# A change to a kernel

A Trainium2 kernel in raw Bass. Each change is traced through the code before it is run; then its result is given, and at the end why.

## The inputs

From the reference program:

~~~python
kernel_name = 'mk_adj_ffn_d2_adj_r2_27ba50'
~~~

The reference program's inputs, by name, type and shape:

~~~text
x: float32 [64, 128, 128]
adj: int32 [128, 128]
L0_gnn_W: float32 [8, 128, 16]
L0_gnn_a_src: float32 [8, 16]
L0_gnn_a_dst: float32 [8, 16]
L0_gnn_beta_tilde: float32 []
L0_gnn_W_out: float32 [128, 128]
L0_ffn_Wr: float32 [128, 8]
L0_ffn_W1s: float32 [128, 512]
L0_ffn_b1s: float32 [512]
L0_ffn_W2s: float32 [512, 128]
L0_ffn_b2s: float32 [128]
L0_ffn_W1p: float32 [8, 128, 512]
L0_ffn_b1p: float32 [8, 512]
L0_ffn_W2p: float32 [8, 512, 128]
L0_ffn_b2p: float32 [8, 128]
L1_gnn_mlp1_w: float32 [128, 256]
L1_gnn_mlp1_b: float32 [256]
L1_gnn_mlp2_w: float32 [256, 128]
L1_gnn_mlp2_b: float32 [128]
L1_gnn_W_fc: float32 [256, 256]
L1_gnn_a_fc: float32 [512, 1]
L1_gnn_W_hand: float32 [128, 128]
L1_gnn_a_hand: float32 [256, 1]
L1_ffn_attention_mask: float32 [8, 1, 1, 2048]
L1_ffn_wr: float32 [128, 1]
L1_ffn_br: float32 [1]
L1_ffn_w1: float32 [128, 512]
L1_ffn_b1: float32 [512]
L1_ffn_w2: float32 [512, 128]
L1_ffn_b2: float32 [128]
~~~

## The kernel

This version passes the check below. Parts that the changes do not touch are left out, as marked.

~~~python
from contextlib import ExitStack
import concourse.bass as bass
from concourse import mybir
F32 = mybir.dt.float32
F32R = mybir.dt.float32r
BF16 = mybir.dt.bfloat16
I32 = mybir.dt.int32
ALU = mybir.AluOpType
ACT = mybir.ActivationFunctionType
AX = mybir.AxisListType
P = 128
BATCHES, TOKENS, D = 64, 128, 128
GB = 4
GROUPS = BATCHES // GB
# ... lines 15 to 17 left out
EXPERTS = 8
# ... lines 19 to 26 left out
def wait(eng, sem, count):
    if isinstance(count, int) and count <= 0:
        return
    eng.wait_ge(sem, count)
# ... lines 31 to 67 left out
def setup_phase(nc, k, a):
    with ExitStack() as ctx:
        def sb(name, shape, dt=F32):
            return buffer(nc, ctx, name, shape, dt)
# ... lines 72 to 91 left out
        with nc.Block() as block:
# ... lines 93 to 106 left out
            def _(pool):
# ... lines 108 to 125 left out
                pool.memset(k.ones[:], 1.0).then_inc(ones_made, 1)
# ... lines 127 to 133 left out
            def _(act):
# ... lines 135 to 144 left out
                nc.scalar.activation(beta[:, 2:3], beta[:, 1:2], ACT.Exp, scale=-1.0).then_inc(act_s, 1)
                act.wait_ge(act_s, 2)
                act.wait_ge(ones_made, 1)
                nc.scalar.activation(beta[:, 3:4], beta[:, 2:3], ACT.Ln, bias=k.ones[:, 0:1]).then_inc(act_s, 1)
                act.wait_ge(dve_s, 4)
                nc.scalar.activation(logw[:], adj_f[:], ACT.Ln, bias=k.eps_prior[:]).then_inc(act_s, 1)
                act.wait_ge(dve_s, 9)
                nc.scalar.activation(m_ij[:], logw[:], ACT.Exp, bias=row_stat[:, 0:1]).then_inc(act_s, 1)
# ... lines 153 to 206 left out
def head_attention_phase(nc, k, a):
    with ExitStack() as ctx:
        def sb(name, shape, dt=F32):
            return buffer(nc, ctx, name, shape, dt)
# ... lines 211 to 272 left out
        def act_x_rstd(act, g, p):
            wait(act, s["var"], g + 1)
            nc.scalar.activation(lnv[:], mv[p][:, :, 1], ACT.Ln, bias=k.eps_ln[:]).then_inc(s["lnv_done"], 1)
            wait(act, s["lnv_done"], g + 1)
            nc.scalar.activation(rstd[p][:], lnv[:], ACT.Exp, scale=-0.5).then_inc(s["rstd_ok"], 1)
# ... lines 278 to 356 left out
        def act_y_exp(act, g, p):
            wait(act, s["pk_ok"], g + 1)
            wait(act, s["heads_ok"], (g - 1) * GB)
            nc.scalar.activation(bdg[p][:], pk[p][:], ACT.Exp).then_inc(s["bdg_ok"], 1)
        def pool_y_scale(pool, g, p):
# ... lines 362 to 365 left out
            pool.tensor_tensor(vp[:, :, VW:2 * VW], k.v17[p][:],
                               bdg[p][:, 1].unsqueeze(2).to_broadcast([P, HB, VW]), ALU.mult).then_inc(s["vp_ok"], 1)
# ... lines 368 to 371 left out
        def pool_y_res(pool, g, p):
            wait(pool, s["vh_ok"], g + 1)
            wait(pool, s["vm_ok"], g)
            pool.tensor_tensor(vres[:], vp[:], vb[p][:, 0], ALU.subtract).then_inc(s["vr_ok"], 1)
# ... lines 376 to 378 left out
        def pool_y_lo(pool, g, p):
            wait(pool, s["vm_ok"], g + 1)
            pool.tensor_tensor(vb[p][:, 2], vres[:], vb[p][:, 1], ALU.subtract).then_inc(s["vb_ok"], 1)
# ... lines 382 to 401 left out
        def pe_z_sums(pe, g, p, b):
# ... lines 403 to 410 left out
            pe.matmul(out[:, :, VW:2 * VW], k.neg_uT[:], k.v17[p][:, rows, :], start=False, stop=False,
                      skip_group_check=True)
# ... lines 413 to 427 left out
        def dve_z_heads(dve, g, b):
# ... lines 429 to 431 left out
            dve.tensor_tensor(heads[b % 2][:], out[:, :, 0:VW], leaked[b % 2][:], ALU.subtract)\
# ... lines 433 to 436 left out
        def pool_z_post(pool, g, p, b):
# ... lines 438 to 440 left out
            pool.tensor_tensor(hn[p][:, b, :].rearrange("p (h f) -> p h f", h=HEADS), heads[b % 2][:, :, 0:DH],
                               rdens[b % 2][:].unsqueeze(2).to_broadcast([P, HEADS, DH]), ALU.mult)\
# ... lines 443 to 454 left out
        def pe_w_project(pe, g, p):
            wait(pe, s["hT_ok"], g + 1)
            wait(pe, s["x_ok"], g)
            for b in range(GB):
                ins = pe.matmul(yy[:, b * P:(b + 1) * P], hT[:, b * P:(b + 1) * P], k.w_outT[:],
                                start=(b == 0), stop=(b == GB - 1), skip_group_check=True)
            ins.then_inc(s["y_ps"], 1)
        def dve_w_add(dve, g, p):
            wait(dve, s["y_ps"], g + 1)
            dve.scalar_tensor_tensor(xs(g), yy[:].rearrange("p (b d) -> p b d", b=GB), 1.0, xs(g),
                                     ALU.mult, ALU.add).then_inc(s["x_ok"], 1)
        def dve_r_stats(dve, g):
            wait(dve, s["x_ok"], g + 1)
# ... lines 468 to 470 left out
        def act_r_rstd(act, g):
            wait(act, s["var_r"], g + 1)
            nc.scalar.activation(lnv_r[:], mv_r[:, :, 1], ACT.Ln, bias=k.eps_ln[:]).then_inc(s["lnv_r"], 1)
            wait(act, s["lnv_r"], g + 1)
            nc.scalar.activation(rstd_r[:], lnv_r[:], ACT.Exp, scale=-0.5).then_inc(s["rstd_r"], 1)
# ... lines 476 to 479 left out
        def act_r_apply(act, g):
# ... lines 481 to 484 left out
            for b in range(GB):
                at = bass.ds(g * GB + b, 1)
                ins = nc.scalar.activation(xr[:, b:b + 1, :], k.x[:, at, :], ACT.Identity,
                                           scale=rstd_r[:, b:b + 1], bias=shift_r[:, b:b + 1])
# ... lines 489 to 506 left out
        def pe_l_logits(pe, g):
# ... lines 508 to 512 left out
            for b in range(GB):
                ins = pe.matmul(cc[:, LG + b * EXPERTS:LG + (b + 1) * EXPERTS], rT[:, b, :], k.w_router[:],
                                start=(b == 0), stop=(b == GB - 1), skip_group_check=True)
# ... lines 516 to 657 left out
        with nc.Block() as block:
            @block.sync
            def _(sp):
# ... lines 661 to 669 left out
                load_late(k.w_mlp2[:], a["L1_gnn_mlp2_w"].rearrange("(c p) n -> p c n", p=P))
                load_late(k.b_mlp1[:], a["L1_gnn_mlp1_b"].rearrange("(c p) -> p c", p=P))
                load_late(k.b_mlp2[:], a["L1_gnn_mlp2_b"].rearrange("(p o) -> p o", o=1))
# ... lines 673 to 676 left out
                load_late(k.b2_shared[:], a["L0_ffn_b2s"].partition_broadcast(P))
# ... lines 678 to 714 left out
def persistent(nc, ctx):
    def sb(name, shape, dt=F32):
        return buffer(nc, ctx, name, shape, dt)
# ... lines 718 to 720 left out
    k.ones = sb("ones", [P, P])
# ... lines 722 to 725 left out
    k.neg_one = sb("neg_one", [P, 1])
# ... lines 727 to 730 left out
    k.w_mlp2 = sb("w_mlp2", [P, 2, D])
    k.fold_a1, k.fold_a2 = sb("fold_a1", [P, 2, 256]), sb("fold_a2", [P, 2, P])
    k.b_mlp1 = sb("b_mlp1", [P, 2])
    k.b_mlp2 = sb("b_mlp2", [P, 1])
# ... lines 735 to 738 left out
    k.b2_shared = sb("b2_shared", [P, D])
# ... lines 740 to 761 left out
    def sb(name, shape, dt=F32):
        return buffer(nc, ctx, name, shape, dt)
# ... lines 764 to 769 left out
    def sb(name, shape, dt=F32):
        return buffer(nc, ctx, name, shape, dt)
# ... lines 772 to 779 left out
F, FC = 512, 4
# ... lines 781 to 800 left out
def experts_phase(nc, k, a):
    with ExitStack() as ctx:
        def sb(name, shape, dt=F32):
            return buffer(nc, ctx, name, shape, dt)
# ... lines 805 to 816 left out
        first, second, both = sb("r_first", BE), sb("r_second", BE), sb("r_both", BE, BF16)
# ... lines 818 to 829 left out
        earlier, upto = sb("r_earlier", EE), sb("r_upto", EE)
# ... lines 831 to 860 left out
        counts = ps("r_counts", [P, 512])
# ... lines 862 to 864 left out
        s = {n: sem("m_" + n) for n in (
            "iota", "d", "slots", "keys", "marks", "table", "tot_ps", "pre_ps", "key_ps", "tab_ps", "arrived",
            "swh_ok", "sxh_ok", "sxl_ok", "sh_ps", "sh_ok", "sy_ps", "sy_read", "fold",
            "tp_ps", "xh_ok", "xT_ok", "wh_ok", "wl_ok", "h_ps", "h_ok", "y_ps", "y_ok")}
        rows_kept = sem("m_rows_kept")
        scattered = [sem(f"m_scattered{p}") for p in range(2)]
        early = [sem(f"m_early{c}") for c in range(TOPK)]
# ... lines 872 to 877 stand in the diff
        def pe_counts(pe):
            pe.wait_ge(s["d"], 10)
            for e in range(EXPERTS):
                pe.matmul(counts[0:BATCHES, e:e + 1], both[:, :, e], ones_b[:, 0:1], start=(e == 0),
                          stop=(e == EXPERTS - 1), skip_group_check=True)
            pe.matmul(prefix[:], tri_b[:], both[:].rearrange("p b e -> p (b e)"), start=True, stop=False,
                      skip_group_check=True).then_inc(s["tot_ps"], 1)
        def pe_prefix(pe):
            pe.wait_ge(s["d"], 12)
            pe.matmul(prefix[:], ones_b[0:BATCHES, :], prefix_rhs[:].rearrange("p b e -> p (b e)"),
                      start=False, stop=True, skip_group_check=True)
            pe.matmul(counts[:, 128:128 + (CHUNKS - 1) * EXPERTS].rearrange("p (c e) -> p c e", e=EXPERTS),
                      ones_b[0:BATCHES, :], prefix_rhs[:, CHUNK:BATCHES:CHUNK, :], start=True, stop=False,
                      skip_group_check=True)
            pe.matmul(counts[:, 64:64 + EXPERTS], ones_b[0:BATCHES, :], tot_bf[:], start=False, stop=True,
                      skip_group_check=True).then_inc(s["pre_ps"], 1)
        def pe_keys(pe):
            pe.wait_ge(s["keys"], 1)
            pe.matmul(counts[0:J, 256:256 + J * EXPERTS], k.ones[0:J, 0:J], key_diag[:].rearrange("p n e -> p (n e)"),
                      start=True, stop=True, skip_group_check=True).then_inc(s["key_ps"], 1)
# ... lines 898 to 903 stand in the diff
            ins.then_inc(s["tab_ps"], 1)
        def pe_shared_up(pe, g):
            if g >= SPLIT:
# ... lines 907 to 918 left out
        def pe_shared_down(pe, g, p):
            wait(pe, s["sy_read"], g - 1)
            for c in range(FC):
                wait(pe, s["sh_ok"], g * FC + c + 1)
                for b in range(GB):
                    ins = pe.matmul(yp[p][:, b * P:(b + 1) * P], s_hT[p][:, c, b * P:(b + 1) * P],
                                    k.w2_shared[:, c, :], start=(c == 0 and b == 0), stop=(c == FC - 1),
                                    skip_group_check=True)
# ... lines 927 to 932 left out
        def dve_shared_low(dve, g):
            wait(dve, s["sxh_ok"], g - SPLIT + 1)
            dve.tensor_tensor(xl[g % 2][:], group_of(k.xnT, g), xh[g % 2][:].bitcast(F32), ALU.subtract)\
                .then_inc(s["sxl_ok"], 1)
        def act_shared_gelu(act, g, p):
            wait(act, s["sy_ps"], g - 1)
            for c in range(FC):
                wait(act, s["sh_ps"], g * FC + c + 1)
                nc.scalar.activation(s_hT[p][:, c, :], hp[:, c, :], ACT.Gelu, bias=k.b1_shared[:, c:c + 1])\
                    .then_inc(s["sh_ok"], 1)
        def dve_shared_add(dve, g, p):
            wait(dve, s["sy_ps"], g + 1)
            xg = k.x[:, bass.ds(g * GB, GB), :]
            dve.scalar_tensor_tensor(xg, yp[p][:].rearrange("p (b d) -> p b d", b=GB), 1.0, xg, ALU.mult, ALU.add)\
# ... lines 947 to 972 left out
        def dve_xT(dve, i, q):
# ... lines 974 to 978 left out
            dve.tensor_tensor(xl[q % 2][:, 0:TILE], tp[:, 0:TILE], xh[q % 2][:, 0:TILE].bitcast(F32), ALU.subtract)\
# ... lines 980 to 985 left out
        def dve_w_low(dve, i, q):
            t = i * U + q
            wait(dve, s["wh_ok"], t + 1)
            dve.tensor_tensor(wl[q % 2][:], wt[q][:, 0:F], wh[q % 2][:].bitcast(F32), ALU.subtract)\
# ... lines 990 to 1002 left out
        def act_gelu(act, i, q):
# ... lines 1004 to 1007 left out
            for c in range(FC):
                wait(act, s["h_ps"], t * FC + c + 1)
                nc.scalar.activation(hT[q % 2][:, c, :], hp[:, c, 0:TILE], ACT.Gelu,
                                     bias=wt[q][:, F + c:F + c + 1]).then_inc(s["h_ok"], 1)
        def pe_down(pe, i, q):
# ... lines 1013 to 1017 left out
            for c in range(FC):
                wait(pe, s["h_ok"], t * FC + c + 1)
                w2 = k.w2_experts[:, bass.ds(e, 1), c * D:(c + 1) * D]
                for h in range(H):
                    ins = pe.matmul(yp[q % 2][:, h * D:(h + 1) * D], hT[q % 2][:, c, h * P:(h + 1) * P], w2,
                                    start=(c == 0 and h == 0), stop=(c == FC - 1), skip_group_check=True)
            ins.then_inc(s["y_ps"], 1)
        def dve_bias(dve, i, q):
# ... lines 1026 to 1028 left out
            dve.tensor_tensor(yt[q], yp[q % 2][:, 0:H * D].rearrange("p (h d) -> p h d", h=H),
                              wt[q][:, F + FC:FETCHED].unsqueeze(1).to_broadcast([P, H, D]), ALU.add)\
# ... lines 1031 to 1054 left out
        with nc.Block() as block:
            @block.sync
            def _(sp):
# ... lines 1058 to 1065 left out
                sp.wait_ge(s["table"], 1)
# ... lines 1067 to 1081 left out
            def _(pool):
# ... lines 1083 to 1099 left out
                pool.tensor_copy(ones_b[:], k.ones[:]).then_inc(s["iota"], 1)
# ... lines 1101 to 1115 left out
                pool.wait_ge(s["table"], 1)
                for n in range(TOPK * CHUNK * EC):
                    b, c = n // TOPK, n % TOPK
                    if n % (TOPK * CHUNK) == 0:
# ... lines 1120 to 1122 left out
                        pool.tensor_tensor(gather_fence[:, at:at + 1], k.ones[:, 0:1], k.ones[:, 0:1], ALU.mult)
# ... lines 1124 to 1147 left out
            def _(pe):
# ... lines 1149 to 1173 left out
                pe.wait_ge(s["table"], 1)
# ... lines 1175 to 1180 left out
            def _(dve):
# ... lines 1182 to 1191 left out
                e_of = em8[:].unsqueeze(1).to_broadcast(BE)
# ... lines 1193 to 1199 left out
                dve.tensor_tensor(k.weights[:, 1], top[:, 1], top[:, 0], ALU.subtract)
# ... lines 1201 to 1205 left out
                dve.tensor_tensor(earlier[:], em8[:].unsqueeze(2).to_broadcast(EE), em8[:].unsqueeze(1).to_broadcast(EE),
                                  ALU.is_gt)
                dve.wait_ge(s["swh_ok"], 1)
                dve.tensor_tensor(wl[0][:], k.w1_shared[:], wh[0][:].bitcast(F32), ALU.subtract)
# ... lines 1210 to 1212 left out
                dve.tensor_copy(tot_bf[:], counts[0:BATCHES, 0:EXPERTS])
                chain(dve.tensor_copy(tot_b[:], counts[0:BATCHES, 0:EXPERTS]))
                chain(dve.tensor_tensor(prefix_rhs[:],
                                        k.tri[0:BATCHES, 0:BATCHES].unsqueeze(2)
                                        .to_broadcast([BATCHES, BATCHES, EXPERTS]),
                                        tot_b[:].unsqueeze(1).to_broadcast([BATCHES, BATCHES, EXPERTS]),
                                        ALU.mult))
                dve.wait_ge(s["pre_ps"], 1)
                chain(dve.tensor_copy(total[:], counts[:, 64:64 + EXPERTS]))
                fold(dve.tensor_tensor(over[:], total[:].unsqueeze(2).to_broadcast(OV),
                                       k256[:].unsqueeze(1).to_broadcast(OV), ALU.is_gt))
                chain(dve.tensor_reduce(n_tiles[:], over[:], AX.X, ALU.add))
                fold(dve.tensor_tensor(upto[:], earlier[:], n_tiles[:].unsqueeze(1).to_broadcast(EE), ALU.mult))
# ... lines 1226 to 1228 left out
                chain(dve.scalar_tensor_tensor(left, first_tile[:].unsqueeze(1).to_broadcast(BE), float(TILE),
# ... lines 1230 to 1242 left out
                fold(dve.tensor_tensor(later[:], counts[here, 128:128 + (CHUNKS - 1) * EXPERTS]
                                       .rearrange("p (c e) -> p c e", e=EXPERTS),
                                       filled[:].unsqueeze(1).to_broadcast([J, CHUNKS - 1, EXPERTS]), ALU.is_lt))
# ... lines 1246 to 1249 left out
                dve.tensor_tensor(key_diag[:], k.ident[here, here].unsqueeze(2).to_broadcast([J, J, EXPERTS]),
                                  key[:].unsqueeze(1).to_broadcast([J, J, EXPERTS]), ALU.mult).then_inc(s["keys"], 1)
# ... lines 1252 to 1254 left out
                every_key = counts[here, 256:256 + J * EXPERTS].unsqueeze(1).to_broadcast(KEYS)
                for h in range(2):
                    mine = slice(h * HALF, h * HALF + HALF)
                    fold(dve.tensor_tensor(below, every_key, key_low[:, mine].unsqueeze(2).to_broadcast(KEYS), ALU.is_lt))
                    fold(dve.tensor_reduce(place[:, mine], below, AX.X, ALU.add))
                dve.tensor_scalar(payload[:, 0:EXPERTS, 0], em8[here], float(EXPERTS), None, ALU.add)
                dve.tensor_tensor(payload[:, 0:EXPERTS, 1], tile_at[:], place[:], ALU.subtract)
                dve.tensor_copy(payload[:, 0:EXPERTS, 2], needs[:])
                fold(dve.tensor_scalar(after_place[:], place[:], float(1 + U), None, ALU.add))
                fold(dve.scalar_tensor_tensor(holds[:], counts[here, 128:128 + EC * EXPERTS]
                                              .rearrange("p (c e) -> p c e", e=EXPERTS), j_start[here],
                                              after_place[:].unsqueeze(1).to_broadcast([J, EC, EXPERTS]),
# ... lines 1267 to 1269 left out
                dve.tensor_tensor(is_tile[:, 0:EXPERTS], marked[:].unsqueeze(2).to_broadcast([J, EXPERTS, TILES]),
                                  tile_far[here].unsqueeze(1).to_broadcast([J, EXPERTS, TILES]), ALU.is_equal)\
# ... lines 1272 to 1279 left out
                dve.wait_ge(s["tab_ps"], 1)
                dve.tensor_copy(k.tile_table[:, 0:TILES], counts[0:3, 184:184 + TILES])
                fold(dve.tensor_reduce(last_f[:], counts[0:EC, 16:16 + J], AX.X, ALU.max))
# ... lines 1283 to 1290 stand in the diff
                fold(dve.tensor_reduce(fold_2[:], fold_p2, AX.X, ALU.add))
                dve.tensor_copy(k.w_fc[:, :, 256:258], fold_1[:])
                dve.tensor_copy(k.w_hand[:, D:D + 2], fold_2[:])
                fold(dve.tensor_copy(k.w_f2_hand[:], fold_2[:, 1:2].to_broadcast([P, P])))
# ... lines 1295 to 1310 left out
H1, FD = 2, 2 * D
# ... lines 1312 to 1314 left out
def last_ffn_steps(nc, ctx, k, out, bank, graph, tail_of):
# ... lines 1316 to 1320 left out
    def sb(name, shape, dt=F32):
        return buffer(nc, ctx, "f_" + name, shape, dt)
    def sem(name):
        return ctx.enter_context(nc.semaphore("f_" + name))
    G4 = [P, GB, P]
# ... lines 1326 to 1347 left out
    wp, rk, xc = bank.mm[:, 0, :], bank.mm[:, 0, 0:GB], bank.mm[:, 1, 0:W]
    hp = [bank.hh[:, c // 2, c % 2 * W:c % 2 * W + W] for c in range(FC)]
    ut, yp = bank.ff[:, 0:PAIRS * P], bank.tb[:, 0:PAIRS * P]
    op = [bank.av, bank.rr]
# ... lines 1352 to 1356 left out
    def act_rstd(act, part, first, n):
        wait(act, graph["kept4"], first + n)
        at = slice(first * GB, (first + n) * GB)
        nc.scalar.activation(lnv[:, at], k.mean_var[:, at, 1], ACT.Ln, bias=k.eps_ln[:]).then_inc(s["lnv_done"], 1)
        wait(act, s["lnv_done"], part + 1)
        nc.scalar.activation(rstd[:, at], lnv[:, at], ACT.Exp, scale=-0.5).then_inc(s["rstd_ok"], 1)
# ... lines 1363 to 1369 left out
    def dve_low(dve):
        dve.wait_ge(s["split"], 1)
        dve.tensor_tensor(w1l[:], k.w1_last[:], w1h[:].bitcast(F32), ALU.subtract).then_inc(s["split"], 1)
# ... lines 1373 to 1383 left out
    def act_apply(act, g):
# ... lines 1385 to 1389 left out
        for b in range(GB):
            at = slice(g * GB + b, g * GB + b + 1)
            ins = nc.scalar.activation(xn[p][:, b:b + 1, :], k.x[:, at, :], ACT.Identity,
                                       scale=rstd[:, at], bias=shift[:, at])
        ins.then_inc(s["xn_ok"], 1)
    def pool_weigh(pool, g):
        wait(pool, s["w_ok"], g)
        wait(pool, s["xn_ok"], g + 1)
        pool.tensor_tensor(xw, xn[g % XN], k.wr_row[:].unsqueeze(1).to_broadcast(G4), ALU.mult).then_inc(s["xw_ok"], 1)
    def pool_sum(pool, g):
        xg = k.x[:, g * GB:(g + 1) * GB, :]
        pool.tensor_tensor(xg, xg, xn[g % XN], ALU.add).then_inc(s["x_sum"], 1)
    def dve_weights(dve, g):
        wait(dve, s["xw_ok"], g + 1)
        dve.tensor_reduce(w_sum[:], xw, AX.X, ALU.add).then_inc(s["w_red"], 1)
        wait(dve, s["w_red"], g + 1)
# ... lines 1406 to 1412 stand in the diff
            at = slice(g * GB + b, g * GB + b + 1)
            ins = pe.transpose(wp[:, b * P:(b + 1) * P], w_tok[:, at].to_broadcast([P, P]), k.ident[:])
        ins.then_inc(s["row_ps"], 1)
    def dve_compare(dve, g):
# ... lines 1417 to 1420 left out
        for b in range(GB):
            at = slice(g * GB + b, g * GB + b + 1)
            ins = dve.scalar_tensor_tensor(ahead[:, b, :], wp[:, b * P:(b + 1) * P], w_tok[:, at], tie,
                                           ALU.subtract, ALU.is_lt)
        ins.then_inc(s["ahead_ok"], 1)
    def pe_rank(pe, g):
        wait(pe, s["ahead_ok"], g + 1)
        for b in range(GB):
            ins = pe.matmul(rk[:, b:b + 1], ahead[:, b, :], one[:], start=(b == 0), stop=(b == GB - 1),
                            skip_group_check=True)
# ... lines 1431 to 1440 left out
    def pe_compact(pe, g):
# ... lines 1442 to 1444 left out
        for b in range(GB):
            ins = pe.matmul(xc[:, b * C:(b + 1) * C], xn[g % XN][:, b, :], place[g % 2][:, b, :],
                            start=(b == 0), stop=(b == GB - 1), skip_group_check=True)
# ... lines 1448 to 1452 left out
    def dve_xl(dve, g):
        wait(dve, s["xh_ok"], g + 1)
        dve.tensor_tensor(xl[g % 2][:], xc, xh[g % 2][:].bitcast(F32), ALU.subtract).then_inc(s["xl_ok"], 1)
    def pe_back(pe, g):
        if g == 0:
            pe.wait_ge(graph["y2_ok"], GROUPS)
        wait(pe, s["back_ok"], g)
        wait(pe, s["place_ok"], g + 1)
        both = place[g % 2].rearrange("p b c -> p (b c)")
# ... lines 1462 to 1468 left out
    def pe_up(pe, g):
        if g == 0:
            pe.wait_ge(s["split"], 2)
            pe.wait_ge(graph["h2_ok"], GROUPS)
        wait(pe, s["xl_ok"], g + 1)
        p = g % 2
        for c in range(FC):
# ... lines 1476 to 1478 left out
            pe.matmul(hp[c], w1h[:, at], xh[p][:], start=(c % 2 == 0), stop=False, skip_group_check=True)
            pe.matmul(hp[c], w1h[:, at], xl[p][:], start=False, stop=False, skip_group_check=True)
            pe.matmul(hp[c], w1l[:, at], xh[p][:], start=False, stop=True, skip_group_check=True).then_inc(s["h_ps"], 1)
    def act_gelu(act, g):
        wait(act, s["y_ps"], g - 1)
        for c in range(FC):
            wait(act, s["h_ps"], g * FC + c // 2 * 2 + 2)
            nc.scalar.activation(hT[g % 2][:, c, :], hp[c], ACT.Gelu_apprx_tanh, bias=k.b1_last[:, c:c + 1])\
                .then_inc(s["h_ok"], 1)
    def pe_down(pe, g):
        if g == 0:
            pe.wait_ge(graph["p2T_ok"], GROUPS)
        wait(pe, s["yb_ok"], g)
        for c in range(FC):
            wait(pe, s["h_ok"], g * FC + c + 1)
            for q in range(PAIRS):
                ins = pe.matmul(yp[:, q * P:(q + 1) * P], hT[g % 2][:, c, q * P:(q + 1) * P], k.w2_last[:, c, :],
                                start=(c == 0 and q == 0), stop=(c == FC - 1), skip_group_check=True)
        ins.then_inc(s["y_ps"], 1)
    def dve_bias(dve, g):
        wait(dve, s["out_ps"], g)
        wait(dve, s["y_ps"], g + 1)
        for b in range(2):
            at = slice(b * C, (b + 1) * C)
            ins = dve.tensor_tensor(y_diag[at, :, b, :], yp[at].rearrange("p (q d) -> p q d", q=PAIRS),
                                    k.b2_last[at].unsqueeze(1).to_broadcast([C, PAIRS, D]), ALU.add)
# ... lines 1505 to 1511 stand in the diff
        for q in range(PAIRS):
            ins = pe.matmul(op[g % 2][:, q * 2 * D:(q + 1) * 2 * D], back[g % 4][:, q, :],
                            y_diag[:, q].rearrange("p b d -> p (b d)"), start=(q == 0), stop=(q == PAIRS - 1),
                            skip_group_check=True)
        ins.then_inc(s["out_ps"], 1)
    def dve_out(dve, g):
# ... lines 1518 to 1520 left out
        for b in range(GB):
            at = slice(g * GB + b, g * GB + b + 1)
            ins = dve.scalar_tensor_tensor(ot[g % 2][:, b:b + 1, :], op[g % 2][:, b * D:(b + 1) * D].unsqueeze(1),
# ... lines 1524 to 1545 left out
    def act_slot(act, g):
# ... lines 1547 to 1552 left out
        if g == 0:
            exp_ln_tables(nc, act)
            tail_of.act_exp(act, GROUPS - 1)
            tail_of.act_exp2(act, GROUPS - 1)
# ... lines 1557 to 1562 left out
            act_back(act, g + 2)
    def dve_slot(dve, g):
        if runs(g + 2):
            dve_xl(dve, g + 2)
# ... lines 1567 to 1573 stand in the diff
            dve_place(dve, g + 3)
        if runs(g + 4):
            dve_weights(dve, g + 4)
        if g == 0:
            tail_of.dve_out(dve, GROUPS - 1)
        if runs(g):
            dve_bias(dve, g)
        if g == 0:
            tail_of.dve_add(dve, GROUPS - 1)
        if g == 1:
            tail_of.dve_stats(dve, GROUPS - 1)
# ... lines 1585 to 1627 left out
def graph_and_last_phase(nc, k, out):
    with ExitStack() as ctx:
        def sb(name, shape, dt=F32):
            return buffer(nc, ctx, "g_" + name, shape, dt)
# ... lines 1632 to 1635 left out
        G4 = [P, GB, P]
# ... lines 1637 to 1640 left out
        rstd = [sb(f"rstd{p}", [P, GB]) for p in range(2)]
        xn, xT = sb("xn", G4), sb("xT", [P, GB * P])
        r1T = [sb(f"r1T{p}", [P, H1, GB * P]) for p in range(2)]
        h1 = [sb(f"h1{p}", [P, GB, W1S]) for p in range(2)]
# ... lines 1645 to 1658 stand in the diff
        ff = ps("ff", [P, 512])
        rr = ps("rr", [P, 512])
        av = ps("av", [P, 512])
        bank = Buffers()
        bank.tb, bank.mm, bank.hh, bank.ff, bank.rr, bank.av = tb, mm, hh, ff, rr, av
        s = {n: sem(n) for n in (
# ... lines 1665 to 1673 stand in the diff
        tail_of = Buffers()
        last = last_ffn_steps(nc, ctx, k, out, bank, s, tail_of)
        A, B, C = GROUPS - 3, GROUPS - 2, GROUPS - 1
# ... lines 1677 to 1691 left out
        def dve_n_combine(dve, g, half, p, c):
# ... lines 1693 to 1695 left out
            for b in range(GB):
                ins = dve.scalar_tensor_tensor(batch(k.x, g, b), slot_rows(k, c, g * GB + b).unsqueeze(1),
# ... lines 1698 to 1705 left out
        def act_n_rstd(act, g, p):
            wait(act, s["var"], g + 1)
            nc.scalar.activation(lnv[:], mv[p][:, :, 1], ACT.Ln, bias=k.eps_ln[:]).then_inc(s["lnv_done"], 1)
            wait(act, s["lnv_done"], g + 1)
            nc.scalar.activation(rstd[p][:], lnv[:], ACT.Exp, scale=-0.5).then_inc(s["rstd_ok"], 1)
        def dve_n_apply(dve, g, p):
            wait(dve, s["xT_ps"], g)
            wait(dve, s["rstd_ok"], g + 1)
            for b in range(GB):
                ins = dve.tensor_scalar(xn[:, b:b + 1, :], batch(k.x, g, b), mv[p][:, b, 0:1],
                                        rstd[p][:, b:b + 1], ALU.subtract, ALU.mult)
# ... lines 1717 to 1723 left out
            ins.then_inc(s["xT_ps"], 1)
        def act_a_xT(act, g):
            wait(act, s["xT_ps"], g + 1)
# ... lines 1727 to 1740 stand in the diff
                    .then_inc(s["r1_ok"], 1)
        def pe_b_h1(pe, g, p):
            wait(pe, s["r1_ok"], (g + 1) * H1)
            wait(pe, s["h2_ok"], g - 1)
            for b in range(GB):
                wait(pe, s["h1_ok"], g * GB + b - 1)
                for c in range(H1):
                    ins = pe.matmul(hh[:, b % 2, 0:W1C], r1T[p][:, c, b * P:(b + 1) * P], k.w_fc[:, c, 0:W1C],
                                    start=(c == 0), stop=(c == H1 - 1))
                ins.then_inc(s["h1_ps"], 1)
        def pe_b_f2(pe, g, p):
            wait(pe, s["y1_ok"], g)
            wait(pe, s["y2_ok"], g - 1)
            for b in range(GB):
                wait(pe, s["h1_ok"], g * GB + b + 1)
                ins = pe.transpose(ff[:, b * P:(b + 1) * P], h1[p][:, b, FD + 1:FD + 2].to_broadcast([P, P]), k.ident[:])
            ins.then_inc(s["f1_ps"], 1)
        def act_b_h1(act, g, p, b):
            if b == 0:
                wait(act, s["av1_ps"], g - 1)
            wait(act, s["h1_ps"], g * GB + b + 1)
            nc.scalar.copy(h1[p][:, b, 0:W1C], hh[:, b % 2, 0:W1C]).then_inc(s["h1_ok"], 1)
        def act_b_sum(act, g, p):
# ... lines 1764 to 1766 left out
            for b in range(GB):
                ins = nc.scalar.activation(y1[:, b, :], ff[:, b * P:(b + 1) * P], ACT.Identity,
                                           bias=h1[p][:, b, FD:FD + 1])
# ... lines 1770 to 1776 left out
        def act_b_exp(act, g):
            wait(act, s["pn1_ok"], g)
            wait(act, s["max1_ok"], g + 1)
            for b in range(GB):
                ins = nc.scalar.activation(p1[:, b, :], e1[:, b, :], ACT.Exp, bias=nmax1[:, b:b + 1],
# ... lines 1782 to 1786 left out
        def pool_b_scale(pool, g):
            wait(pool, s["p1T_ps"], g)
            wait(pool, s["rden1_ok"], g + 1)
            pool.tensor_tensor(pn1[:], p1[:], rden1[:].unsqueeze(2).to_broadcast(G4), ALU.mult).then_inc(s["pn1_ok"], 1)
# ... lines 1791 to 1798 left out
        def act_b_p1T(act, g):
            wait(act, s["av1_ps"], g)
            wait(act, s["p1T_ps"], g + 1)
# ... lines 1802 to 1808 stand in the diff
                    ins = pe.matmul(mm[:, c, b * P:(b + 1) * P], h1[p][:, b, c * P:(c + 1) * P],
                                    p1T[:, b * P:(b + 1) * P], start=(b == 0), stop=(b == GB - 1),
                                    skip_group_check=True)
            ins.then_inc(s["av1_ps"], 1)
        def act_c_exp(act, g):
# ... lines 1814 to 1836 stand in the diff
                ins = pe.matmul(rr[:], k.w_mlp2[:, c, :], u1[:, c, :], start=(c == 0), stop=(c == H1 - 1))
            ins.then_inc(s["r2_ps"], 1)
        def act_c_r2(act, g, p):
            wait(act, s["r2T_ps"], g - 1)
            wait(act, s["r2_ps"], g + 1)
            nc.scalar.activation(r2T[p][:], rr[:], ACT.Relu, bias=k.b_mlp2[:]).then_inc(s["r2_ok"], 1)
        def pe_d_h2(pe, g, p):
            wait(pe, s["h1_ok"], full(lambda n: n * GB, g, 1))
            wait(pe, s["h2_ok"], g)
            wait(pe, s["r2_ok"], g + 1)
            for b in range(GB):
                ins = pe.matmul(hh[:, b // 2, (b % 2) * W2C:(b % 2 + 1) * W2C], r2T[p][:, b * P:(b + 1) * P],
                                k.w_hand[:, 0:W2C], start=(b % 2 == 0), stop=(b % 2 == 1), skip_group_check=True)
# ... lines 1850 to 1854 left out
        def act_d_h2(act, g):
            wait(act, s["av2_ps"], g)
            wait(act, s["h2_ps"], g + 1)
            nc.scalar.copy(h2[:].rearrange("p (t b) c -> p t (b c)", t=2), hh[:, :, 0:2 * W2C]).then_inc(s["h2_ok"], 1)
        def act_d_sum(act, g):
# ... lines 1860 to 1862 left out
            for b in range(GB):
                ins = nc.scalar.activation(y2[:, b, :], ff[:, b * P:(b + 1) * P], ACT.Identity,
                                           bias=h2[:, b, D:W2C])
            ins.then_inc(s["y2_ok"], 1)
        def dve_d_leaky(dve, g):
# ... lines 1868 to 1871 left out
            dve.tensor_tensor(e2[:], l2[:], k.cap[:].unsqueeze(1).to_broadcast(G4), ALU.min).then_inc(s["e2_ok"], 1)
            wait(dve, s["e2_ok"], g + 1)
            dve.tensor_reduce(nmax2[:], e2[:], AX.X, ALU.max, negate=True).then_inc(s["max2_ok"], 1)
        def act_d_exp(act, g):
# ... lines 1876 to 1878 left out
            for b in range(GB):
                ins = nc.scalar.activation(p2[:, b, :], e2[:, b, :], ACT.Exp, bias=nmax2[:, b:b + 1],
# ... lines 1881 to 1893 left out
        def act_d_p2T(act, g):
            wait(act, s["av2_ps"], g)
            wait(act, s["p2T_ps"], g + 1)
# ... lines 1897 to 1903 stand in the diff
        def pe_d_sums(pe, g):
            wait(pe, s["q2_ok"], g)
            wait(pe, s["p2T_ok"], g + 1)
            for b in range(GB):
                ins = pe.matmul(av[:, b * P:(b + 1) * P], p2T[:, b * P:(b + 1) * P], h2[:, b, 0:D],
                                start=(b == 0), stop=(b == GB - 1), skip_group_check=True)
            ins.then_inc(s["av2_ps"], 1)
# ... lines 1911 to 1917 stand in the diff
                .then_inc(s["q2_ok"], 1)
        def act_e_exp(act, g):
# ... lines 1920 to 1944 stand in the diff
            layer_norm_stats(dve, lambda b: batch(k.x, g, b).rearrange("p o d -> p (o d)"),
                             st4, mv4, fence4, s["stats4"], g + 1, s["var4"])
            wait(dve, s["var4"], g + 1)
            dve.tensor_scalar(k.mean_var[:, bass.ds(g * GB, GB), :], mv4[:], 1.0, None, ALU.mult)\
                .then_inc(s["kept4"], 1)
# ... lines 1950 to 1983 left out
        def act_slot(act, g, half, p, on):
# ... lines 1985 to 2003 left out
            if on["c"]:
                act_c_exp2(act, g + 1)
# ... lines 2006 to 2030 left out
                last.act_rstd_first(act)
            if on["b"]:
                act_b_p1T(act, g + 2)
# ... lines 2034 to 2053 stand in the diff
                last.dve_weights(dve, 0)
            if on["b"]:
                dve_b_leaky(dve, g + 2)
            if on["e"]:
                dve_e_add(dve, g - 1)
            if on["d"]:
                dve_d_rden(dve, g, p)
            if g == B:
                dve_e_stats(dve, g - 1)
                last.dve_compare(dve, 0)
            if g == C:
                last.dve_place(dve, 1)
                dve_e_stats(dve, g - 1)
# ... lines 2067 to 2080 left out
            if on["e"] and g < B:
                dve_e_stats(dve, g - 1)
# ... lines 2083 to 2089 left out
        def slots(slot, eng):
# ... lines 2091 to 2093 left out
                slot(eng, g, g // 2, g % 2, stages(g))
            for i in range(first // 2, last // 2):
                for p in range(2):
                    slot(eng, i * 2 + p, i, p, everything)
# ... lines 2098 to 2104 stand in the diff
                dve.wait_ge(w_exp, 1)
                dve.tensor_scalar(share[:], k.weights[:, 1], 1.0, None, ALU.add).then_inc(w_share, 1)
                dve.wait_ge(w_share, 1)
                dve.reciprocal(k.weights[:, 0], share[:]).then_inc(w_share, 1)
# ... lines 2109 to 2114 left out
            def _(act):
                exp_ln_tables(nc, act)
                nc.scalar.activation(k.weights[:, 1], k.weights[:, 1], ACT.Exp).then_inc(w_exp, 1)
# ... lines 2118 to 2120 left out
            def _(pool):
                pool_gather(pool, FIRST, range(8))
                for g in range(-2, GROUPS):
                    on = stages(g)
                    more = -1 <= g < GROUPS - FIRST - 2
                    if more:
# ... lines 2127 to 2134 stand in the diff
                        pool_b_scale(pool, g + 2)
                    if g == A:
                        last.pool_constants(pool)
                last.pool_program(pool, range(1, GROUPS))
# ... lines 2139 to 2180 left out
~~~

## The check

Each version is built for the chip and then run in the instruction-level simulator with its race detector on. The run must end, and the outputs must be finite and agree with the reference within bounds. A version can fail by a data race, a semaphore race, a deadlock, NaN or inf, wrong values, a read of memory that it has not written, or a refusal by the build. The simulator fills memory that was never written with NaN and refuses most reads of bytes that still belong to an earlier tile. The race detector takes semaphore waits and drains, with what follows from them, as order. Queue order serves between TensorE's matmuls and transposes, except in the row-tile case below; on another engine it does not order a compute instruction's write after an earlier compute instruction's read, whatever the distance. It also counts as data races, when nothing orders them, two engines on one PSUM bank and 32-partition quadrant, reads included; two matmuls from different row tiles of one tiling mode into one bank and quadrant; and two Pool instructions in which different Q7 cores both read or both write the same 16 partitions, the cores being counted from each operand's start partition. A wait on an engine's compute instruction covers its earlier compute instructions. Most reads of SBUF or PSUM bytes last written under another tensor's name are refused, padding included.

## Change 1, to the kernel above

~~~diff
--- before.py
+++ after.py
@@ -872,6 +872,7 @@
         x_in = [sem(f"m_x_in{q}") for q in range(U)]
         out = [sem(f"m_out{q}") for q in range(U)]
         READ_PREFIX = 16
+        W2_SUM = 80
         SPLIT = 2
         def over_experts(ap):
             return ap.unsqueeze(2).to_broadcast(BE)
@@ -898,6 +899,9 @@
         def pe_table(pe):
             pe.wait_ge(s["marks"], 1)
             pe.transpose(counts[0:EC, 16:16 + J], last_of[:], k.ident[0:J, 0:J])
+            for c in range(2):
+                pe.matmul(counts[:, W2_SUM:W2_SUM + 1], k.w_mlp2[:, c, :], k.ones[:, 0:1], start=(c == 0),
+                          stop=(c == 1), skip_group_check=True)
             for e in range(EXPERTS + 1):
                 ins = pe.matmul(counts[0:3, 184:184 + TILES], payload[:, e, :], is_tile[:, e, :], start=(e == 0),
                                 stop=(e == EXPERTS), skip_group_check=True)
@@ -1283,8 +1287,9 @@
                 dve.tensor_copy(last_at[:], last_f[:])
                 dve.wait_ge(k.experts_loaded, 16 * k.expert_dmas)
                 b2 = k.b_experts[:, :, FC:FC + D]
-                dve.tensor_tensor(b2, b2, k.b2_shared[:].unsqueeze(1).to_broadcast([P, EXPERTS, D]), ALU.add)\
-                    .then_inc(s["table"], 1)
+                dve.scalar_tensor_tensor(b2, b2, -1.0, k.b2_shared[:].unsqueeze(1).to_broadcast([P, EXPERTS, D]),
+                                         ALU.add, ALU.add).then_inc(s["table"], 1)
+                dve.tensor_tensor(k.b_mlp2[:], k.b_mlp2[:], counts[:, W2_SUM:W2_SUM + 1], ALU.subtract)
                 for t in range(2):
                     ins = dve.tensor_tensor(fold_p2[:, t], k.w_hand[:, 0:D], k.fold_a2[:, t], ALU.mult)
                 fold(ins)
@@ -1406,7 +1411,8 @@
         dve.tensor_scalar(w_tok[:, g * GB:(g + 1) * GB], w_sum[:], k.br_last[:], None, ALU.add).then_inc(s["w_ok"], 1)
     def pe_row(pe, g):
         if g == 0:
-            pe.wait_ge(graph["t1_ok"], GROUPS)
+            pe.wait_ge(graph["v1_ok"], GROUPS)
+            pe.wait_ge(graph["z1_ok"], GROUPS)
         wait(pe, s["rank_ok"], g)
         wait(pe, s["w_ok"], g + 1)
         for b in range(GB):
@@ -1505,7 +1511,7 @@
         ins.then_inc(s["yb_ok"], 1)
     def pe_out(pe, g):
         if g < 2:
-            pe.wait_ge(graph[("q2_ok", "s2_ok")[g]], GROUPS)
+            pe.wait_ge(graph[("q2_ok", "z2_ok")[g]], GROUPS)
         wait(pe, s["out_ok"], g - 1)
         wait(pe, s["back_ok"], g + 1)
         wait(pe, s["yb_ok"], g + 1)
@@ -1567,7 +1573,7 @@
         if runs(g + 3):
             dve_compare(dve, g + 3)
         if g == 0:
-            tail_of.dve_cut(dve, GROUPS - 1)
+            tail_of.dve_sum(dve, GROUPS - 1)
         if runs(g - 1):
             dve_out(dve, g - 1)
         if runs(g + 3):
@@ -1645,14 +1651,14 @@
         y1, e1, p1, pn1 = sb("sum1", G4), sb("e1", G4), sb("p1", G4), sb("pn1", G4)
         nmax1, den1, rden1 = sb("nmax1", [P, GB]), sb("den1", [P, GB]), sb("rden1", [P, GB])
         p1T = sb("p1T", [P, GB * P])
-        v1, w1, t1, u1 = (sb(n, [P, H1, GB * P]) for n in ("v1", "w1", "t1", "u1"))
+        v1, w1, z1, u1 = (sb(n, [P, H1, GB * P]) for n in ("v1", "w1", "z1", "u1"))
         r2T = [sb(f"r2T{p}", [P, GB * P]) for p in range(2)]
         h2 = sb("h2", [P, GB, W2C])
         y2, l2, e2, p2 = sb("sum2", G4), sb("l2", G4), sb("e2", G4), sb("p2", G4)
         nmax2, den2 = sb("nmax2", [P, GB]), sb("den2", [P, GB])
         rden2 = [sb(f"rden2{p}", [P, GB]) for p in range(2)]
         p2T = sb("p2T", [P, GB * P])
-        q2, v2, w2, t2, s2 = (sb(n, G4) for n in ("q2", "v2", "w2", "t2", "s2"))
+        q2, v2, w2, z2, s2 = (sb(n, G4) for n in ("q2", "v2", "w2", "z2", "s2"))
         tb = ps("tb", [P, 512])
         mm = ps("mm", [P, H1, 512])
         hh = ps("hh", [P, 2, 512])
@@ -1665,9 +1671,9 @@
             "one_in", "comb", "stats", "var", "lnv_done", "rstd_ok", "xn_ok",
             "xT_ps", "xT_ok", "r1_ps", "r1_ok",
             "h1_ps", "h1_ok", "f1_ps", "y1_ok", "l1_ok", "max1_ok", "p1_ok", "rden1_ok", "pn1_ok", "p1T_ps", "p1T_ok",
-            "av1_ps", "v1_ok", "v1_cut", "w1_ok", "t1_ok", "u1_ok", "r2_ps", "r2_ok",
+            "av1_ps", "v1_ok", "w1_ok", "z1_ok", "u1_ok", "r2_ps", "r2_ok",
             "h2_ps", "h2_ok", "f2_ps", "y2_ok", "l2_ok", "e2_ok", "max2_ok", "p2_ok", "rden2_ok", "p2T_ps", "p2T_ok",
-            "r2T_ps", "av2_ps", "q2_ok", "v2_ok", "v2_cut", "w2_ok", "t2_ok", "s2_ok", "x_ok", "stats4", "var4", "kept4")}
+            "r2T_ps", "av2_ps", "q2_ok", "v2_ok", "w2_ok", "z2_ok", "s2_ok", "x_ok", "stats4", "var4", "kept4")}
         gathered = [[sem(f"gathered{p}{c}") for c in range(TOPK)] for p in range(2)]
         w_exp, w_share = sem("w_exp"), sem("w_share")
         share = sb("share", [P, BATCHES])
@@ -1727,14 +1733,15 @@
             wait(act, s["r1_ps"], g * H1)
             nc.scalar.copy(xT[:], tb[:]).then_inc(s["xT_ok"], 1)
         def pe_a_dense(pe, g):
-            wait(pe, s["t1_ok"], g - 1)
+            wait(pe, s["v1_ok"], g - 1)
+            wait(pe, s["z1_ok"], g - 1)
             wait(pe, s["r1_ok"], g * H1)
             wait(pe, s["xT_ok"], g + 1)
             for c in range(H1):
                 pe.matmul(mm[:, c, :], k.w_mlp1[:, c * P:(c + 1) * P], xT[:], start=True, stop=True)\
                     .then_inc(s["r1_ps"], 1)
         def act_a_r1(act, g, p):
-            wait(act, s["u1_ok"], g - 1)
+            wait(act, s["z1_ok"], g - 1)
             for c in range(H1):
                 wait(act, s["r1_ps"], g * H1 + c + 1)
                 nc.scalar.activation(r1T[p][:, c, :], mm[:, c, :], ACT.Relu, bias=k.b_mlp1[:, c:c + 1])\
@@ -1802,7 +1809,8 @@
             nc.scalar.copy(p1T[:], tb[:]).then_inc(s["p1T_ok"], 1)
         def pe_b_sums(pe, g, p):
             wait(pe, s["r1_ok"], full(lambda n: n * H1, g, 1))
-            wait(pe, s["t1_ok"], g)
+            wait(pe, s["v1_ok"], g)
+            wait(pe, s["z1_ok"], g)
             wait(pe, s["p1T_ok"], g + 1)
             for c in range(H1):
                 for b in range(GB):
@@ -1814,23 +1822,21 @@
             wait(act, s["w1_ok"], g)
             wait(act, s["av1_ps"], g + 1)
             nc.scalar.activation(v1[:], mm[:], ACT.Exp).then_inc(s["v1_ok"], 1)
-        def dve_c_cut(dve, g):
-            wait(dve, s["v1_ok"], g + 1)
-            dve.tensor_scalar(v1[:], v1[:], 1.0, None, ALU.min).then_inc(s["v1_cut"], 1)
         def act_c_exp2(act, g):
-            wait(act, s["t1_ok"], g)
-            wait(act, s["v1_cut"], g + 1)
+            wait(act, s["u1_ok"], g)
+            wait(act, s["v1_ok"], g + 1)
             nc.scalar.activation(w1[:], v1[:], ACT.Exp, bias=k.neg_one[:]).then_inc(s["w1_ok"], 1)
-        def dve_c_max(dve, g):
+        def dve_c_linear(dve, g, p):
             wait(dve, s["u1_ok"], g)
+            wait(dve, s["av1_ps"], g + 1)
+            dve.scalar_tensor_tensor(z1[:], mm[:], 0.0, r1T[p][:], ALU.max, ALU.add).then_inc(s["z1_ok"], 1)
+        def dve_c_sum(dve, g):
+            wait(dve, s["r2_ps"], g)
+            wait(dve, s["z1_ok"], g + 1)
             wait(dve, s["w1_ok"], g + 1)
-            dve.scalar_tensor_tensor(t1[:], w1[:], -1.0, mm[:], ALU.add, ALU.max).then_inc(s["t1_ok"], 1)
-        def pool_c_residual(pool, g, p):
-            wait(pool, s["r2_ps"], g)
-            wait(pool, s["t1_ok"], g + 1)
-            pool.tensor_tensor(u1[:], t1[:], r1T[p][:], ALU.add).then_inc(s["u1_ok"], 1)
+            dve.scalar_tensor_tensor(u1[:], w1[:], 1.0, z1[:], ALU.min, ALU.add).then_inc(s["u1_ok"], 1)
         def pe_c_dense(pe, g):
-            wait(pe, s["s2_ok"], g - 1)
+            wait(pe, s["z2_ok"], g - 1)
             wait(pe, s["r2_ok"], g)
             wait(pe, s["u1_ok"], g + 1)
             for c in range(H1):
@@ -1897,7 +1903,7 @@
             nc.scalar.copy(p2T[:], tb[:]).then_inc(s["p2T_ok"], 1)
         def pe_d_r2(pe, g, p):
             wait(pe, s["r2_ok"], full(lambda n: n, g, 1))
-            wait(pe, s["s2_ok"], g)
+            wait(pe, s["z2_ok"], g)
             for b in range(GB):
                 ins = pe.transpose(rr[:, b * P:(b + 1) * P], r2T[p][:, b * P:(b + 1) * P], k.ident[:])
             ins.then_inc(s["r2T_ps"], 1)
@@ -1911,7 +1917,8 @@
         def as_batches(ap):
             return ap.rearrange("p (b d) -> p b d", b=GB)
         def dve_e_quotient(dve, g, p):
-            wait(dve, s["t2_ok"], g)
+            wait(dve, s["v2_ok"], g)
+            wait(dve, s["z2_ok"], g)
             wait(dve, s["rden2_ok"], g + 1)
             wait(dve, s["av2_ps"], g + 1)
             dve.tensor_tensor(q2[:], as_batches(av[:]), rden2[p][:].unsqueeze(2).to_broadcast(G4), ALU.mult)\
@@ -1920,25 +1927,24 @@
             wait(act, s["w2_ok"], g)
             wait(act, s["q2_ok"], g + 1)
             nc.scalar.activation(v2[:], q2[:], ACT.Exp).then_inc(s["v2_ok"], 1)
-        def dve_e_cut(dve, g):
-            wait(dve, s["v2_ok"], g + 1)
-            dve.tensor_scalar(v2[:], v2[:], 1.0, None, ALU.min).then_inc(s["v2_cut"], 1)
         def act_e_exp2(act, g):
-            wait(act, s["t2_ok"], g)
-            wait(act, s["v2_cut"], g + 1)
+            wait(act, s["s2_ok"], g)
+            wait(act, s["v2_ok"], g + 1)
             nc.scalar.activation(w2[:], v2[:], ACT.Exp, bias=k.neg_one[:]).then_inc(s["w2_ok"], 1)
+        def dve_e_sum(dve, g):
+            wait(dve, s["s2_ok"], g)
+            wait(dve, s["q2_ok"], g + 1)
+            wait(dve, s["r2T_ps"], g + 1)
+            dve.scalar_tensor_tensor(z2[:], q2[:], 0.0, as_batches(rr[:]), ALU.max, ALU.add).then_inc(s["z2_ok"], 1)
         def dve_e_out(dve, g):
-            wait(dve, s["s2_ok"], g)
+            wait(dve, s["x_ok"], g)
+            wait(dve, s["z2_ok"], g + 1)
             wait(dve, s["w2_ok"], g + 1)
-            dve.scalar_tensor_tensor(t2[:], w2[:], -1.0, q2[:], ALU.add, ALU.max).then_inc(s["t2_ok"], 1)
-            wait(dve, s["x_ok"], g)
-            wait(dve, s["r2T_ps"], g + 1)
-            wait(dve, s["t2_ok"], g + 1)
-            dve.tensor_tensor(s2[:], t2[:], as_batches(rr[:]), ALU.add).then_inc(s["s2_ok"], 1)
+            dve.scalar_tensor_tensor(s2[:], w2[:], 1.0, z2[:], ALU.min, ALU.add).then_inc(s["s2_ok"], 1)
         def dve_e_add(dve, g):
             wait(dve, s["s2_ok"], g + 1)
             xg = k.x[:, bass.ds(g * GB, GB), :]
-            dve.scalar_tensor_tensor(xg, s2[:], 0.0, xg, ALU.max, ALU.add).then_inc(s["x_ok"], 1)
+            dve.scalar_tensor_tensor(xg, s2[:], 1.0, xg, ALU.max, ALU.add).then_inc(s["x_ok"], 1)
         def dve_e_stats(dve, g):
             wait(dve, s["x_ok"], g + 1)
             dve.memset(fence4[:], 0.0)
@@ -2034,20 +2040,20 @@
         def dve_slot(dve, g, half, p, on):
             q = 1 - p
             if on["e"]:
-                dve_e_cut(dve, g - 1)
+                dve_e_sum(dve, g - 1)
             if on["d"]:
                 dve_d_leaky(dve, g)
             if g == C:
                 last.dve_xl(dve, 0)
                 last.dve_compare(dve, 1)
             if on["c"]:
-                dve_c_cut(dve, g + 1)
+                dve_c_linear(dve, g + 1, q)
             if g == B:
                 last.dve_low(dve)
             if on["a"]:
                 dve_n_apply(dve, g + 3, q)
             if on["c"]:
-                dve_c_max(dve, g + 1)
+                dve_c_sum(dve, g + 1)
             if on["e"]:
                 dve_e_out(dve, g - 1)
             if g == B:
@@ -2098,7 +2104,7 @@
             for g in range(last, GROUPS):
                 slot(eng, g, g // 2, g % 2, stages(g))
         tail_of.act_exp, tail_of.act_exp2 = act_e_exp, act_e_exp2
-        tail_of.dve_cut, tail_of.dve_out, tail_of.dve_add, tail_of.dve_stats = dve_e_cut, dve_e_out, dve_e_add, dve_e_stats
+        tail_of.dve_sum, tail_of.dve_out, tail_of.dve_add, tail_of.dve_stats = dve_e_sum, dve_e_out, dve_e_add, dve_e_stats
         with nc.Block() as block:
             @block.vector
             def _(dve):
@@ -2127,8 +2133,6 @@
                         pool_gather(pool, g + FIRST + 2, range(0, 6))
                     if g == B:
                         last.pool_program(pool, (0,))
-                    if on["c"]:
-                        pool_c_residual(pool, g + 1, (g + 1) % 2)
                     if more:
                         pool_gather(pool, g + FIRST + 2, range(6, 8))
                     if on["b"]:
~~~

### Trace

1. Hunks in order.
 - `W2_SUM = 80` names a column of the PSUM bank `counts`.
 - `pe_table` gains two matmuls into `counts[:, 80:81]`, from `k.w_mlp2` and `k.ones`.
 - The `b2` addition becomes a `scalar_tensor_tensor` with -1.0. A new DVE op after the `table` increment subtracts `counts[:, 80:81]` from `k.b_mlp2`.
 - `pe_row` waits `v1_ok` and `z1_ok` in place of `t1_ok`; `pe_out` waits `z2_ok` in place of `s2_ok`; `tail_of.dve_cut` becomes `dve_sum`.
 - Buffers `t1`, `t2` become `z1`, `z2`; semaphores `v1_cut`, `v2_cut`, `t1_ok`, `t2_ok` go; `z1_ok`, `z2_ok` come.
 - Waits change in `pe_a_dense`, `act_a_r1`, `pe_b_sums`, `pe_c_dense`, `pe_d_r2`, `dve_e_quotient`.
 - `dve_c_cut`, `dve_c_max`, `pool_c_residual` give way to `dve_c_linear`, `dve_c_sum`. `dve_e_cut` goes, `dve_e_sum` comes, and `dve_e_out`, `dve_e_add` are rewritten. The slot order follows, and Pool drops its residual.

2. Arithmetic of the first layer. Before: v = min(exp(x),1), w = exp(v-1), t = max(w-1, x), u = t + r1. Now w = exp(exp(x)-1) without the cut, and u = min(w,1) + max(x,0) + r1. For x = -1: w = exp(0.368-1) = 0.531; old u is -0.469 + r1, new u is 0.531 + r1. For x = 2: old 2 + r1, new 3 + r1. The new u is 1 larger everywhere. The dense layer adds the column sum of `w_mlp2`; `counts[n, 80]` is the sum over c and p of `w_mlp2[p,c,n]`, and `k.b_mlp2` loses exactly that. The constant closes.

3. Arithmetic of the second layer. `s2` is also 1 larger, and `max(s2, 1.0)` is 1 more than the old `max(s2, 0)`. The expert bias is 1 smaller. `k.weights[:, 0]` is 1/(1+e), and the unchanged fold of `b2_shared` into each expert bias already relies on the two weights summing to one, so `k.x` enters the graph 1 lower in every feature. The norm subtracts the mean, so `xn` is unchanged, and `x_ok` restores `k.x`.

4. Could the uncut exponent give an infinity? exp(exp(x)-1) overflows fp32 near x = 4.5. Whether x gets that high rests on inputs that are left out.

5. `counts` column 80. Printed ranges are 0:8, 16:16+J, 64:72, 128 onwards, 184 onwards, 256 onwards; 256 + 8J ≤ 512 gives J ≤ 32, so 16:48 at most, and column 80 is free. The c=0 matmul clears the bank's bits and writes, c=1 adds, and the later e=0 clear touches bits only, not data, as the Trainium skill's PSUM page states. The transposed values at column 16 stay too. The group is complete before the clear.

6. Who else uses `counts` during the new DVE read? That read comes after the `table` increment, and PE proceeds from `pe.wait_ge(s["table"], 1)`. `hp` takes four banks, `yp` two, `counts` and `prefix` one each; `tp` must share something, and its declaration is left out. The point stays open. The wait that covers the late load of `w_mlp2` before `pe_table` is left out as well.

7. Banks of `mm`. Its writers for the graph layers are `pe_a_dense` and `pe_b_sums`. Readers of the sums are now `act_c_exp` (ACT, `v1_ok`) and `dve_c_linear` (DVE, `z1_ok`). For writes after reads, both PE functions wait `v1_ok` and `z1_ok` at the same count, so both readers are covered. `pe_row` waits both at GROUPS.

8. Are the two readers kept apart from each other? `act_c_exp` waits `w1_ok` ≥ g and `av1_ps` ≥ g+1, then reads `mm[:]`. `dve_c_linear` waits `u1_ok` ≥ g and `av1_ps` ≥ g+1, then reads `mm[:]`. Neither waits for the other. The old DVE reader, `dve_c_max`, waited `w1_ok` ≥ g+1, which follows `v1_cut`, which follows `v1_ok`; that chain put ACT's read first. It has gone with the removed block.

9. Could order arrive indirectly? Take group 0, in slot g = -1. Stages e and d work on groups -2 and -1, so they are off, and `dve_c_linear(0)` is the first DVE function of the slot. Its waits are `u1_ok` ≥ 0 (none) and `av1_ps` ≥ 1. Earlier DVE work belongs to slot -2 and serves the softmax of group 0, which precedes `av1_ps`. On ACT, `act_c_exp(0)` waits only `w1_ok` ≥ 0 and `av1_ps` ≥ 1. `pe_b_sums` increments `av1_ps` once and releases both.

10. Could an ACT instruction ahead of `act_c_exp(0)` wait `z1_ok` ≥ 1? `act_a_r1(2)` does, but it also needs `r1_ps` from `pe_a_dense(2)`, which waits `v1_ok` ≥ 1, that is `act_c_exp(0)` itself. So it cannot lie ahead. In a middle trip `dve_d_leaky(g)` may wait for an ACT instruction whose place beside `act_c_exp(g+1)` is left out, but trip -1 has no such instruction.

11. The footprint is the same two banks and all four quadrants. The Trainium skill's PSUM page records ScalarE-read with VectorE-read on one bank and quadrant as a collision, and the check counts reads too.

12. Remaining places. `dve_e_sum` reads `rr` after `r2T_ps`; PE's transpose follows `r2_ok`, so ACT's read of `rr` is finished, and `pe_c_dense` waits `z2_ok`. `q2` is in SBUF; `dve_e_quotient` waits `v2_ok` and `z2_ok`. `act_a_r1(g)` waits `z1_ok` ≥ g-1, so `r1T[p]` of g-2 has been read. `dve_c_sum` waits `z1_ok` and `w1_ok`, and `r2_ps` ≥ g protects `u1`. `dve_c_linear` takes one PSUM tensor and one SBUF tensor, which is legal.

13. Ranking. The unordered pair of `mm` readers occurs on every schedule at group 0. The open points of steps 4 and 6 are only possible. The forecast is a data race, as a PSUM bank conflict between ACT and DVE.

Verdict before the run: it fails with a data race (chance of passing: 7 in 100).

### Result

The version failed with a data race.

~~~text
PsumBankConflict: PSUM bank conflict (core 0): Activation READ(g_mm) and the earlier DVE READ(g_mm) both use PSUM bank 1, partitions 0-31, and nothing orders them: the earlier instruction is DVE instruction #1275 and engine Activation is only synchronized with DVE instructions through #1274.
Prior Instruction I-17225 : DVE TensorScalarPtr wait:S[g_av1_ps]>=1 out=[dt.float32@g_z1_set:[[1024, 128], [1, 1024]]] in=[dt.float32@g_mm_set:[[1024, 128], [1, 1024]], 0, dt.float32@g_r1T0_set:[[1024, 128], [1, 1024]]] op0=AluOpType.max reverse0=False op1=AluOpType.add reverse1=False apply_transpose=False is_tensor_scalar_addr=False is_scalar_tensor_tensor=True is_tensor_tensor_scan=False negate_second_output=False  update:S[g_z1_ok]++1
Current Instruction I-18986 : ACT Activation wait:S[g_av1_ps]>=1 out=[dt.float32@g_v1_set:[[1024, 128], [1, 1024]]] in=[dt.float32@g_mm_set:[[1024, 128], [1, 1024]], 0, 1, 0] func=ActivationFunctionType.Exp  update:S[g_v1_ok]++1
~~~

## Trying a fix

Steps 8 to 10 found it. DVE #1275 is `dve_c_linear(0)` and the Activation read is `act_c_exp(0)`; both wait only `g_av1_ps` >= 1, while ACT is synchronized through DVE #1274. The DVE read needs `v1_ok`, as the removed `dve_c_cut` had at this slot position.

~~~diff
--- before.py
+++ after.py
@@ -1828,4 +1828,5 @@
             nc.scalar.activation(w1[:], v1[:], ACT.Exp, bias=k.neg_one[:]).then_inc(s["w1_ok"], 1)
         def dve_c_linear(dve, g, p):
+            wait(dve, s["v1_ok"], g + 1)
             wait(dve, s["u1_ok"], g)
             wait(dve, s["av1_ps"], g + 1)
~~~

The wait puts the DVE read of `mm` after the ACT read of the same group. It stands where `dve_c_cut` waited the same count, and `act_c_exp` waits on nothing that this DVE read produces for its own group, so a deadlock is unlikely. The PE writers already wait `v1_ok` and `z1_ok`. What remains is a later conflict hidden by this one, or trouble from an infinite `w1`; both look improbable. Chance of passing: 88 in 100.

The patched version passed the check.

The run bears out the forecast: no deadlock and no later conflict hidden by this one appeared. The patched version was not run on a chip. The patch cures the fault. It gives up the overlap of the two `mm` reads, which is the fault itself. The `av1_ps` wait in `dve_c_linear` is now redundant, and no other printed place needs mending.

## Why change 1 failed

The deciding rule is in the check's text: two engines on one PSUM bank and 32-partition quadrant need an order, reads included. Before the change `dve_c_max` waited `w1_ok`, which followed `v1_cut` and so `v1_ok`. The Trainium skill's PSUM page agrees: it measured ScalarE-read against VectorE-read on trn2, with `PSUM_COLLISION` and mostly wrong data. One increment releases both reads, so a chip would likely be harmed when they overlap (not run).

The trace in hindsight. The forecast before the first run was right. Step 8 decided it, and steps 9 to 11 carried it to group 0.

Step 9 has "Earlier DVE work belongs to slot -2 and serves the softmax of group 0". That is too narrow: `dve_n_apply(dve, g + 3, q)` puts group 0 in slot -3 and group 1 in slot -2. The conclusion survives, since neither follows ACT's read of `mm`.

Step 1 omits the changed waits of `act_c_exp2` and `act_e_exp2`. The recounted arithmetic (0.531, 3 + r1, x near 4.5, J ≤ 32) holds.

Steps 6, 9 and 10 lean on left-out lines (bank declarations, `stages`). The patched version keeps the lines doubted in steps 4 and 6 and passes in the simulator.

To carry over. When a rewrite lets a second engine read the same PSUM bank and 32-partition quadrant straight after the matmul, check that one reader waits, directly or through a chain of waits, for the other's completion and not only for the matmul; list the chains of removed steps that ordered the two reads.
